# A change to a kernel

A Trainium2 kernel in Tile for eight cores. Each change is traced through the code before it is run; then its result is given, and at the end why.

## The inputs

From the reference program:

~~~python
kernel_name = 'mk_cond_seq_d2_seqx_r2_caf0f7'
~~~

The reference program's inputs, by name, type and shape, before any split over the cores:

~~~text
x: bfloat16 [16, 512, 512]
cond_2048: bfloat16 [16, 1024]
mask_BxS_ff1: bfloat16 [16, 512]
mask_BxSx1_fk1: bfloat16 [16, 512, 1]
L0_cond_norm_w: bfloat16 [512]
L0_cond_norm_b: bfloat16 [512]
L0_cond_q_w: bfloat16 [512, 512]
L0_cond_q_b: bfloat16 [512]
L0_cond_k_w: bfloat16 [512, 512]
L0_cond_k_b: bfloat16 [512]
L0_cond_v_w: bfloat16 [512, 512]
L0_cond_v_b: bfloat16 [512]
L0_cond_emb_w: bfloat16 [1024, 1024]
L0_cond_emb_b: bfloat16 [1024]
L0_cond_sb_norm_w: bfloat16 [512]
L0_cond_sb_norm_b: bfloat16 [512]
L0_cond_out_w: bfloat16 [512, 512]
L0_cond_out_b: bfloat16 [512]
L1_cond_ln_w: bfloat16 [512]
L1_cond_ln_b: bfloat16 [512]
L1_cond_Wq: bfloat16 [512, 512]
L1_cond_bq: bfloat16 [512]
L1_cond_Wk: bfloat16 [512, 512]
L1_cond_bk: bfloat16 [512]
L1_cond_Wv: bfloat16 [512, 512]
L1_cond_bv: bfloat16 [512]
L1_cond_W_emb: bfloat16 [1024, 1024]
L1_cond_b_emb: bfloat16 [1024]
L1_cond_ln2_w: bfloat16 [512]
L1_cond_ln2_b: bfloat16 [512]
L1_cond_W_out: bfloat16 [512, 512]
L1_cond_b_out: bfloat16 [512]
~~~

## The kernel

This version passes the check below.

~~~python
import numpy as np
import concourse.bass as bass
import concourse.tile as tile
from concourse import mybir
from concourse.libnrt import ArmIdentity, get_dma_mask_from_physical
F32 = mybir.dt.float32
BF = mybir.dt.bfloat16
ALU = mybir.AluOpType
ACTF = mybir.ActivationFunctionType
ENG = mybir.EngineType
AX = mybir.AxisListType
P = 128
T = 512
D = 512
NT = 4
KT = 4
H0, L0D = 16, 32
EPS = 1e-5
NB = 2
CORES = 8
def input_shard_spec():
    a = ("core_a", "core_b", "hbm")
    return {
        "x": (a, None, None),
        "cond_2048": (a, None),
        "mask_BxS_ff1": (a, None),
        "mask_BxSx1_fk1": (a, None, None),
    }
def _phys_of_rank(arm, rank):
    want = arm.logical - arm.logical % 8 + rank
    base = int(arm) - int(arm) % 8
    for k in range(base, base + 8):
        other = ArmIdentity(k, n=128)
        if other.logical == want:
            return other.pa
    raise AssertionError("rank not on this chip")
class Kern:
    def __init__(self, tc, ins, outs):
        self.tc, self.nc, self.ins, self.out = tc, tc.nc, ins, outs[0]
    def load(self):
        nc, ins = self.nc, self.ins
        c = self.const
        self.xs = [c.tile([P, NT, D], BF, name=f"x{b}") for b in range(NB)]
        src = [ins["x"][b].rearrange("(t p) d -> p t d", p=P) for b in range(NB)]
        self.W = {}
        for n in ("L0_cond_q_w", "L0_cond_k_w", "L0_cond_v_w", "L0_cond_out_w",
                  "L1_cond_Wq", "L1_cond_Wk", "L1_cond_Wv", "L1_cond_W_out"):
            self.W[n] = c.tile([P, KT, D], BF, name="w_" + n)
        for n in ("L0_cond_emb_w", "L1_cond_W_emb"):
            self.W[n] = c.tile([P, 8, 2 * D], BF, tag="emb", name="w_" + n)
        def ld(eng, n):
            eng.dma_start(out=self.W[n][:], in_=ins[n].rearrange("(k p) o -> p k o", p=P))
        self.rows = [c.tile([32, P], BF, name="rows0"), c.tile([P, P], BF, name="rows1")]
        self.col = {}
        self.nrows = [0, 0]
        def row(eng, i, key, ap, n):
            at = self.nrows[i]
            eng.dma_start(out=self.rows[i][at : at + n, :], in_=ap)
            self.col[key] = (i, at, n)
            self.nrows[i] += n
        def vec(n):
            return ins[n].rearrange("(k p) -> k p", p=P)
        for t in (0, 2):
            nc.sync.dma_start(out=self.xs[0][:, t : t + 2, :], in_=src[0][:, t : t + 2, :])
        for n in ("L0_cond_norm_w", "L0_cond_norm_b", "L0_cond_q_b", "L0_cond_k_b"):
            row(nc.scalar, 0, n, vec(n), 4)
        ld(nc.sync, "L0_cond_q_w")
        row(nc.gpsimd, 0, "mask0", ins["mask_BxS_ff1"].rearrange("b (t p) -> (b t) p", p=P), 8)
        ld(nc.sync, "L0_cond_k_w")
        ld(nc.sync, "L0_cond_v_w")
        self.brow = {}
        def br(eng, n):
            self.brow[n] = c.tile([P, D], BF, name="br_" + n)
            eng.dma_start(out=self.brow[n][:], in_=ins[n].rearrange("(o d) -> o d", o=1).broadcast_to([P, D]))
        br(nc.scalar, "L0_cond_v_b")
        nc.sync.dma_start(out=self.xs[1][:], in_=src[1])
        def rows_late():
            row(nc.sync, 1, "cond", ins["cond_2048"].rearrange("b (k p) -> (b k) p", p=P), 16)
            for n, k in (("L0_cond_sb_norm_w", 4), ("L0_cond_sb_norm_b", 4), ("L0_cond_emb_b", 8),
                         ("L1_cond_ln_w", 4), ("L1_cond_ln_b", 4), ("L1_cond_bq", 4),
                         ("L1_cond_ln2_w", 4), ("L1_cond_ln2_b", 4), ("L1_cond_b_emb", 8)):
                row(nc.sync, 1, n, vec(n), k)
            row(nc.sync, 1, "mask1", ins["mask_BxSx1_fk1"].rearrange("b (t p) o -> (b t) (p o)", p=P), 8)
        def weights_late():
            ld(nc.sync, "L0_cond_emb_w")
            br(nc.sync, "L0_cond_out_b")
            for n in ("L0_cond_out_w", "L1_cond_Wk", "L1_cond_Wv", "L1_cond_Wq"):
                ld(nc.sync, n)
            br(nc.sync, "L1_cond_bv")
            br(nc.sync, "L1_cond_b_out")
            ld(nc.sync, "L1_cond_W_out")
            ld(nc.sync, "L1_cond_W_emb")
        self.rows_late, self.weights_late = rows_late, weights_late
    def consts(self):
        nc, c = self.nc, self.const
        self.ident = c.tile([P, P], BF, name="ident")
        nc.gpsimd.memset(self.ident[:], 0.0)
        nc.gpsimd.affine_select(out=self.ident[:], in_=self.ident[:], compare_op=ALU.not_equal, fill=1.0,
                                base=0, pattern=[[-1, P]], channel_multiplier=1)
        self.ones = c.tile([1, P], BF, name="ones")
        nc.gpsimd.memset(self.ones[:], 1.0)
        self.onec = c.tile([P, 1], BF, name="onec")
        nc.gpsimd.memset(self.onec[:], 1.0)
        self.mhalf = c.tile([P, 8], F32, name="mhalf")
        nc.gpsimd.memset(self.mhalf[:], -0.5)
        self.att_bd = []
        for i in range(NB):
            t = c.tile([P, 4, P], BF, name=f"attbd{i}")
            nc.gpsimd.memset(t[:], 0.0)
            self.att_bd.append(t)
        self.hones = c.tile([P, 2], BF, name="hones")
        nc.gpsimd.memset(self.hones[:], 0.0)
        nc.gpsimd.memset(self.hones[0:64, 0:1], 1.0)
        nc.gpsimd.memset(self.hones[64:128, 1:2], 1.0)
        self.cols = [c.tile([P, P], F32, name=f"cols{i}") for i in range(2)]
    def make_cols(self, i):
        nc, n = self.nc, self.nrows[i]
        pt = self.ps.tile([P, P], BF, tag="g", name=f"pt_rows{i}")
        nc.tensor.transpose(pt[:, :n], self.rows[i][:n, :], self.ident[:n, :n])
        nc.vector.tensor_copy(self.cols[i][:, :n], pt[:, :n])
    def C(self, key, i=None, n=1):
        w, at, cnt = self.col[key]
        if i is None:
            return self.cols[w][:, at : at + cnt]
        return self.cols[w][:, at + i : at + i + n]
    def mask_prep(self, m):
        nc, c = self.nc, self.const
        t = c.tile([P, 8], F32, name="t_" + m)
        nc.vector.tensor_scalar(t[:], self.C(m), -1.0, 1e6, ALU.add, ALU.mult)
        e, w = self.ew[m], self.mw[m]
        nc.scalar.activation(e[:], t[:], ACTF.Exp)
        nc.vector.tensor_tensor(w[:], e[:], self.C(m), ALU.mult)
    def cond_prep(self):
        nc, c = self.nc, self.const
        u = c.tile([P, 16], F32, name="u_c")
        nc.vector.tensor_scalar(u[:], self.C("cond"), 0.5, None, ALU.mult)
        th = c.tile([P, 16], F32, name="th_c")
        nc.scalar.activation(th[:], u[:], ACTF.Tanh)
        nc.vector.scalar_tensor_tensor(self.scT[:], th[:], 1.0, u[:], ALU.add, ALU.mult)
    LAT = 0.17
    INF = 1e9
    def op(self, eng, dur, ready, fn):
        at = ready + self.LAT
        if eng == "T":
            at = max(at, self.tpe)
            self.tpe = at + dur
        else:
            iv = self.busy[eng]
            for a, e in iv:
                if e <= at:
                    continue
                if a - at >= dur:
                    break
                at = max(at, e)
            iv.append((at, at + dur))
            iv.sort()
        self.ops.append((at, len(self.ops), fn))
        return at + dur
    def probe(self, eng, dur, ready):
        at = ready + self.LAT
        for a, e in self.busy[eng]:
            if e <= at:
                continue
            if a - at >= dur:
                break
            at = max(at, e)
        return at + dur
    def take(self, tag):
        pool = self.gslots() if tag == "g" else self.slots[tag]
        i = min(range(len(pool)), key=lambda k: pool[k])
        at = pool[i]
        assert at < self.INF, tag
        pool[i] = self.INF
        return pool, i, at
    def gslots(self):
        if self.att_left == 0 and min(self.slots["sc"]) < min(self.slots["g"]):
            return self.slots["sc"]
        return self.slots["g"]
    def gtile(self, sl, shape, dt, name):
        if sl[0] is self.slots["sc"]:
            return self.tile(self.pss, shape, dt, "sc", name)
        return self.tile(self.ps, shape, dt, "g", name)
    @staticmethod
    def free(slot, at):
        slot[0][slot[1]] = at
    def need(self, *tags):
        for tag in tags:
            while min(self.slots[tag]) >= self.INF:
                yield "t", tag
    def spawn(self, prio, gen):
        self.threads.append([prio, len(self.threads), gen, 0.0, "g", None])
    def advance(self):
        while self.threads:
            best = None
            for th in self.threads:
                prio, n, gen, ready, slot, key = th
                if key is not None and key[0] == "t":
                    ready = min(self.slots[key[1]])
                    if ready >= self.INF:
                        continue
                elif key is not None:
                    if key[1] not in self.done:
                        continue
                    ready = max(ready, self.done[key[1]])
                if slot == "sc":
                    ready = max(ready, sorted(self.slots["sc"])[1])
                elif slot == "g":
                    ready = max(ready, min(self.gslots()))
                k = (0, prio, n) if ready + self.LAT <= self.tpe + 0.02 else (1, ready, prio)
                if best is None or k < best[0]:
                    best = (k, th)
            th = best[1]
            try:
                r = next(th[2])
            except StopIteration:
                self.threads.remove(th)
                continue
            th[3], th[4], th[5] = 0.0, "-", None
            if isinstance(r, tuple) and r[0] in ("w", "t"):
                th[5] = r
            elif isinstance(r, tuple):
                th[3], th[4] = r
            else:
                th[3], th[4] = r, "g"
    def emit(self, lo, hi):
        for at, n, fn in sorted((o for o in self.ops if lo <= o[0] < hi), key=lambda o: o[:2]):
            fn()
    class Lazy:
        def __init__(self, make):
            self.make, self.t = make, None
        def __getitem__(self, k):
            if self.t is None:
                self.t = self.make()
            return self.t[k]
    def tile(self, pool, shape, dt, tag, name, **kw):
        return self.Lazy(lambda: pool.tile(shape, dt, tag=tag, name=name, **kw))
    def wtile(self, shape, dt, tag, name):
        return self.tile(self.work, shape, dt, tag, name, bufs=len(self.slots[tag]))
    def emb(self, L, ready):
        nc, c = self.nc, self.const
        wn, bn, gn, sn = (("L0_cond_emb_w", "L0_cond_emb_b", "L0_cond_sb_norm_w", "L0_cond_sb_norm_b"),
                          ("L1_cond_W_emb", "L1_cond_b_emb", "L1_cond_ln2_w", "L1_cond_ln2_b"))[L]
        yield ready
        sl = self.take("g")
        pe = self.gtile(sl, [P, 8, 2], F32, f"pe{L}")
        rhs = self.scT[:].rearrange("p (b k) -> p k b", b=2)
        def mm(j):
            for k in range(8):
                nc.tensor.matmul(pe[:, j, :], self.W[wn][:, k, j * P : (j + 1) * P], rhs[:, k, :],
                                 start=(k == 0), stop=(k == 7))
        r = max(ready, sl[2])
        for j in range(8):
            r = self.op("T", 0.22, r if j == 0 else 0, lambda j=j: mm(j))
            if j % 2 == 1:
                yield 0.0, "-"
        e = c.tile([P, 8, 2], F32, name=f"e{L}")
        half = c.tile([P, 4, 2], F32, name=f"half{L}")
        G = c.tile([P, 4, 2], F32, name=f"G{L}")
        S = c.tile([P, 4, 2], F32, name=f"S{L}")
        def col(key, n):
            return self.C(key).rearrange("p (j o) -> p j o", o=1).broadcast_to([P, n, 2])
        v = nc.vector
        r = self.op("D", 0.1, r, lambda: v.tensor_tensor(e[:], pe[:], col(bn, 8), ALU.add))
        self.free(sl, r)
        r = self.op("D", 0.08, r, lambda: v.tensor_scalar(half[:], e[:, 0:4, :], 1.0, 0.5, ALU.add, ALU.mult))
        self.op("D", 0.08, r, lambda: v.tensor_tensor(G[:], half[:], col(gn, 4), ALU.mult))
        r = self.op("D", 0.08, r, lambda: v.tensor_tensor(S[:], half[:], col(sn, 4), ALU.mult))
        r = self.op("D", 0.08, r, lambda: v.scalar_tensor_tensor(S[:], e[:, 4:8, :], 0.5, S[:], ALU.mult, ALU.add))
        self.GS[L] = (G, S)
        self.done["emb", L] = r
    def ln(self, src, ts, name, ready):
        nc = self.nc
        n = len(ts)
        yield from self.need("z")
        sl = self.take("z")
        mv = self.tile(self.small, [P, 2, 2], F32, "mv", f"mv_{name}")
        rs = self.tile(self.small, [P, 2], F32, "rs", f"rs_{name}")
        z = self.wtile([P, 2, D], BF, "z", f"z_{name}")
        r = 0
        for i, t in enumerate(ts):
            st = self.tile(self.small, [P, 6], F32, "st", f"st_{name}{t}")
            r1 = self.op("D", 0.6, ready[i], lambda st=st, t=t: nc.vector.bn_stats(st[:], src[:, t, :]))
            r1 = self.op("D", 0.08, r1, lambda st=st, i=i: nc.vector.bn_aggr(mv[:, i, :], st[:]))
            r = max(r, r1)
        def rstd():
            nc.gpsimd.tensor_scalar(rs[:, :n], mv[:, :n, 1], EPS, None, ALU.add)
            nc.gpsimd.tensor_tensor(rs[:, :n], rs[:, :n], self.mhalf[:, 0:n], ALU.pow)
        r = self.op("P", 1.0, r, rstd)
        rz = []
        for i, t in enumerate(ts):
            at = max(r, sl[2])
            e = "P" if self.probe("P", 1.54, at) < self.probe("D", 0.33, at) else "D"
            eng = nc.gpsimd if e == "P" else nc.vector
            rz.append(self.op(e, 1.54 if e == "P" else 0.33, at, lambda i=i, t=t, eng=eng: eng.tensor_scalar(
                z[:, i, :], src[:, t, :], mv[:, i, 0:1], rs[:, i : i + 1], ALU.subtract, ALU.mult)))
        self.rz = (z, sl, max(rz))
    def affine(self, eng, out, in_, w, b):
        nc = self.nc
        if eng == "A":
            nc.scalar.activation(out, in_, ACTF.Identity, scale=w, bias=b)
        else:
            nc.vector.tensor_scalar(out, in_, w, b, ALU.mult, ALU.add)
    def xpose(self, z, zs, n, name, r):
        nc = self.nc
        sl = self.take("g")
        pt = self.gtile(sl, [P, KT, n * P], BF, f"pt_{name}")
        def tr(k):
            for i in range(n):
                nc.tensor.transpose(pt[:, k, i * P : (i + 1) * P], z[:, i, k * P : (k + 1) * P], self.ident[:])
        r = max(r, sl[2])
        ends = []
        for k in range(KT):
            ends.append(self.op("T", 0.07 * n, r if k == 0 else 0, lambda k=k: tr(k)))
        self.free(zs, ends[-1])
        return pt, ends[-1], sl
    def to_xT(self, src, ts, wn, bn, xT, name, ready):
        yield from self.ln(src, ts, name, ready)
        rz = self.rz
        yield rz[2]
        self.to_xT2(rz, ts, wn, bn, xT, name)
    def to_xT2(self, rz, ts, wn, bn, xT, name):
        n, t0 = len(ts), ts[0] * P
        z, zs, r = rz
        pt, end, sl = self.xpose(z, zs, n, name, r)
        r = 0
        da, dd = 0.27 + 0.09 * n, 0.06 + 0.13 * n
        for k in range(KT):
            e = "A" if self.probe("A", da, end) < self.probe("D", dd, end) else "D"
            r = max(r, self.op(e, da if e == "A" else dd, end, lambda k=k, e=e: self.affine(
                e, xT[:, k, t0 : t0 + n * P], pt[:, k, :], self.C(wn, k), self.C(bn, k))))
        self.free(sl, r)
        self.rx = r
    def proj(self, lhs, rhs, n, name, ready, more=None):
        nc = self.nc
        sl = self.take("g")
        pt = self.gtile(sl, [P, 512], F32, name)
        def mm():
            for k in range(KT):
                nc.tensor.matmul(pt[:, :n], lhs(k), rhs(k), start=(k == 0), stop=(k == KT - 1 and more is None))
        idle = max(ready, sl[2]) - max(self.tpe, sl[2] + self.LAT) - 0.3
        if n == 512 and idle > 0.5:
            w = self.W["L0_cond_q_w"]
            def keep():
                for i in range(min(8, int(idle / 0.27))):
                    nc.tensor.matmul(pt[:, :n], self.ident[:], w[:, 0, :n], start=True, stop=True)
            self.op("T", idle, sl[2], keep)
        end = self.op("T", 0.06 + 1.03 * n / 512, max(ready, sl[2]), mm)
        if more is not None:
            end = self.op("T", 0.27, more[1], lambda: more[0](pt))
        return pt, end, sl
    def front0(self, b):
        nc = self.nc
        yield from self.need("xT")
        xs_, qs, ks, vs = (self.take(t) for t in ("xT", "QT", "KT", "V"))
        xT = self.wtile([P, KT, T], BF, "xT", f"xT0_{b}")
        QT = self.wtile([P, 4, T], BF, "QT", f"QT{b}")
        KTt = self.wtile([P, 4, T], BF, "KT", f"KT{b}")
        V = self.wtile([P, NT, H0, 33], BF, "V", f"V0_{b}")
        self.q0[b] = (QT, KTt, V, qs, ks, vs)
        rx = 0
        zs = []
        for ts in ([0, 1], [2, 3]):
            yield from self.ln(self.xs[b], ts, f"a{b}{ts[0]}", [2.5 + 0.4 * (t // 2) for t in ts] if b == 0 else [10.5, 10.5])
            zs.append(self.rz)
        if b == 0:
            sl = self.take("g")
            self.free(sl, self.op("D", 0.4, 5.5, self.prep0))
        for ts, rz in zip(([0, 1], [2, 3]), zs):
            yield rz[2]
            self.to_xT2(rz, ts, "L0_cond_norm_w", "L0_cond_norm_b", xT, f"a{b}{ts[0]}")
            rx = max(rx, self.rx)
        def ew(t):
            nc.gpsimd.tensor_copy(V[:, t, :, 32:33], self.ew["mask0"][:, b * 4 + t : b * 4 + t + 1].rearrange("p (a o) -> p a o", a=1).broadcast_to([P, H0, 1]))
        def qk(g):
            for i, (dst, wn, bn) in enumerate(((QT, "L0_cond_q_w", "L0_cond_q_b"), (KTt, "L0_cond_k_w", "L0_cond_k_b"))):
                yield max(rx, 7.8 + 1.7 * i)
                pq, end, sl = self.proj(lambda k, wn=wn: self.W[wn][:, k, g * P : (g + 1) * P], lambda k: xT[:, k, :], T, f"pq{b}{g}", max(rx, 7.8 + 1.7 * i))
                e = "A" if self.probe("A", 0.57, end) < self.probe("D", 0.66, end) else "D"
                def evac(e=e, dst=dst, pq=pq, bn=bn):
                    if e == "A":
                        nc.scalar.activation(dst[:, g, :], pq[:], ACTF.Identity, bias=self.C(bn, g))
                    else:
                        nc.vector.tensor_scalar(dst[:, g, :], pq[:], self.C(bn, g), None, ALU.add)
                r = self.op(e, 0.57 if e == "A" else 0.66, end, evac)
                self.free(sl, r)
                self.done["qk", b, g] = max(r, self.done.get(("q", b, g), 0))
                if i == 0:
                    self.done["q", b, g] = r
                    del self.done["qk", b, g]
        def v(t):
            yield from self.need("bm")
            s = self.mw["mask0"][:, b * 4 + t : b * 4 + t + 1]
            bs = self.take("bm")
            bm = self.wtile([P, D], BF, "bm", f"bm0_{b}{t}")
            rb = self.op("P", 0.14, 7.5, lambda: ew(t))
            rb = self.op("P", 1.54, max(bs[2], 9.7), lambda: nc.gpsimd.tensor_scalar(bm[:], self.brow["L0_cond_v_b"][:], s, None, ALU.mult))
            rw = max(rx, 11.2)
            yield rw
            pv, end, sl = self.proj(lambda k: xT[:, k, t * P : (t + 1) * P], lambda k: self.W["L0_cond_v_w"][:, k, :], T, f"pv{b}{t}", rw)
            r = self.op("D", 0.66, max(end, rb), lambda: nc.vector.scalar_tensor_tensor(
                V[:, t, :, 0:32], pv[:].rearrange("p (h l) -> p h l", h=H0), s,
                bm[:].rearrange("p (h l) -> p h l", h=H0), ALU.mult, ALU.add))
            self.free(sl, r)
            self.free(bs, r)
            self.done["v", b, t] = r
            self.rv = end
        yield from qk(0)
        for t in range(NT):
            yield from v(t)
            if t == 1:
                yield from qk(1)
        for g in range(2, 4):
            yield from qk(g)
        self.free(xs_, self.tpe)
    def att0(self, b):
        nc = self.nc
        yield "w", ("qk", b, 0)
        QT, KTt, V, qs, ks, vs = self.q0[b]
        yield from self.need("y")
        ysl = self.take("y")
        y = self.wtile([P, NT, D], BF, "y", f"y0_{b}")
        self.y0[b] = (y, ysl)
        pend = []
        def av(half, g, prs, r):
            sl = self.take("g")
            py = self.gtile(sl, [P, 2, 4, 33], F32, f"py{b}{g}{half}")
            def mm():
                for j in range(2):
                    for rr in range(4):
                        for mt in range(NT):
                            nc.tensor.matmul(py[:, j, rr, :], prs[mt // 2][0][:, rr, mt % 2, j * P : (j + 1) * P], V[:, mt, 4 * g + rr, :],
                                             start=(mt == 0), stop=(mt == NT - 1))
            end = self.op("T", 0.9, max(r, sl[2]), mm)
            for pr, ps in prs:
                self.free(ps, end)
            rd = self.rcp[b][:, (half * 4 + g) * 8 : (half * 4 + g) * 8 + 8].rearrange("p (j r o) -> p j r o", j=2, o=1)
            e = self.op("D", 0.12, end, lambda: nc.vector.reciprocal(rd, py[:, :, :, 32:33]))
            e = self.op("D", 0.34, e, lambda: nc.vector.tensor_tensor(
                y[:, half * 2 : half * 2 + 2, g * P : (g + 1) * P].rearrange("p j (r l) -> p j r l", r=4),
                py[:, :, :, 0:32], rd.broadcast_to([P, 2, 4, 32]), ALU.mult))
            self.free(sl, e)
            if g == 3:
                self.done["y0", b, half] = e
            return end
        for half in range(2):
            q0 = half * 256
            for g in range(4):
                if half == 0:
                    yield "w", ("qk", b, g)
                rq = self.done["qk", b, g]
                prs, r = [], 0
                for mp in range(2):
                    yield from self.need("pr")
                    yield max(rq, min(self.slots["pr"])), "sc"
                    yield from self.need("pr")
                    psl = self.take("pr")
                    pr = self.tile(self.pp, [P, 4, 2, 256], BF, "probs", f"probs{b}{g}{half}{mp}")
                    prs.append((pr, psl))
                    s0, s1 = self.take("sc"), self.take("sc")
                    sc = [self.tile(self.pss, [P, 2, 2, 256], F32, "sc", f"sc{b}{g}{half}{mp}{i}") for i in range(2)]
                    def mm(mp=mp, sc=sc, g=g, q0=q0):
                        for j in range(2):
                            mt = 2 * mp + j
                            for rr in range(4):
                                rows = slice(32 * rr, 32 * rr + 32)
                                nc.tensor.matmul(sc[rr // 2][:, rr % 2, j, :], KTt[rows, g, mt * P : (mt + 1) * P], QT[rows, g, q0 : q0 + 256], start=True, stop=True)
                    end = self.op("T", 0.65, max(rq, s0[2], s1[2]), mm)
                    for i, sl in enumerate((s0, s1)):
                        r = self.op("A", 0.905, max(end, psl[2]), lambda i=i, pr=pr, sc=sc: nc.scalar.activation(
                            pr[:, 2 * i : 2 * i + 2, :, :], sc[i][:], ACTF.Exp))
                        self.free(sl, r)
                    if mp == 0 and pend:
                        if half == 0 and g == 1:
                            yield "w", ("v", b, 3)
                        p = pend.pop()
                        ra = max(p[3], self.done["v", b, 3])
                        yield ra
                        av(p[0], p[1], p[2], ra)
                pend.append((half, g, prs, r))
        p = pend.pop()
        yield p[3]
        end = av(*p)
        for sl in (qs, ks, vs):
            self.free(sl, end)
        self.att_left -= 1
    def post(self, L, b, y, ry, xb, dst, ts, name):
        nc = self.nc
        wn = ("L0_cond_out_w", "L1_cond_W_out")[L]
        n = len(ts)
        yield from self.ln(y, ts, f"p{name}", ry)
        z, zs, r = self.rz
        yield "w", ("emb", L)
        r = max(r, self.done["emb", L])
        G, S = self.GS[L]
        yield from self.need("hT", "th")
        yield r
        yield from self.need("hT", "th")
        hs, ths = self.take("hT"), self.take("th")
        pt, end, sl = self.xpose(z, zs, n, f"p{name}", r)
        hT = self.wtile([P, KT, 2 * P], BF, "hT", f"hT{name}")
        th = self.wtile([P, KT, 2 * P], BF, "th", f"th{name}")
        w = n * P
        rr = []
        for k in range(KT):
            da, dd = 0.27 + 0.09 * n, 0.06 + 0.13 * n
            e = "A" if self.probe("A", 2 * da, end) < self.probe("D", dd, end) else "D"
            rd = self.op(e, da if e == "A" else dd, max(end, hs[2]), lambda k=k, e=e: self.affine(
                e, hT[:, k, :w], pt[:, k, :], G[:, k, b : b + 1], S[:, k, b : b + 1]))
            ra = self.op("A", 0.27 + 0.09 * n, max(end, ths[2]), lambda k=k: nc.scalar.activation(
                th[:, k, :w], pt[:, k, :], ACTF.Tanh, scale=G[:, k, b : b + 1], bias=S[:, k, b : b + 1]))
            rr.append(max(ra, rd))
        self.free(sl, max(rr))
        r = 0
        for kk in (0, 2):
            r = max(r, self.op("D", 0.06 + 0.27 * n, max(rr[kk : kk + 2]), lambda kk=kk: nc.vector.scalar_tensor_tensor(
                th[:, kk : kk + 2, :w], th[:, kk : kk + 2, :w], 1.0, hT[:, kk : kk + 2, :w], ALU.add, ALU.mult)))
        self.free(hs, r)
        for i, t in enumerate(ts):
            yield r
            at = max(r, self.tpe) + 1.3
            byact = self.probe("A", 0.49, at + 0.25) < self.probe("D", 0.62, at)
            xr = self.xready[L, b]
            po, end, sl = self.proj(lambda k, i=i: th[:, k, i * P : (i + 1) * P], lambda k: self.W[wn][:, k, :], 512, f"po{name}{t}", r,
                                    (lambda po, t=t: nc.tensor.matmul(po[:], self.ident[:], xb[:, t, :], start=False, stop=True), xr) if byact else None)
            if byact:
                e = self.op("A", 0.49, end, lambda po=po, t=t: nc.scalar.copy(dst[:, t, :], po[:]))
            else:
                e = self.op("D", 0.62, max(end, xr), lambda po=po, t=t: nc.vector.tensor_tensor(dst[:, t, :], po[:], xb[:, t, :], ALU.add))
            self.free(sl, e)
            self.done["x", L, b, t] = e
        self.free(ths, end)
    def addbias(self, src, bn, ts, dst, r):
        e = r
        for t in ts:
            e = self.op("P", 1.11, r, lambda t=t: self.nc.gpsimd.tensor_tensor(dst[:, t, :], src[:, t, :], self.brow[bn][:], ALU.add))
        return e
    def mid(self, b, ts):
        nc = self.nc
        half = ts[-1] // 2
        yield "w", ("y0", b, half)
        if b not in self.x1:
            self.x1[b] = self.wtile([P, NT, D], BF, "x1", f"x1_{b}")
        x1 = self.x1[b]
        r = self.done["y0", b, half]
        self.xready[0, b] = max(self.xready.get((0, b), 0), self.addbias(self.xs[b], "L0_cond_out_b", ts, self.xs[b], 26.0))
        y, ysl = self.y0[b]
        yield from self.post(0, b, y, [r] * len(ts), self.xs[b], x1, ts, f"0{b}{ts[0]}")
        if ts[-1] == 3:
            self.free(ysl, self.tpe)
        if b not in self.st:
            yield from self.need("xT", "KT", "QT", "V")
            st = self.st[b] = {}
            for k, tag, shape in (("xT", "xT", [P, KT, T]), ("EK", "KT", [P, NT, D]), ("EQ", "QT", [P, 4, T]), ("V", "V", [P, NT, 4, 129])):
                st[k] = self.wtile(shape, BF, tag, f"{k}1_{b}")
                st["s", k] = self.take(tag)
        st = self.st[b]
        rs = max(st["s", k][2] for k in ("xT", "EK", "EQ", "V"))
        xT, EK, V, EQ = st["xT"], st["EK"], st["V"], st["EQ"]
        rx1 = [max(self.done["x", 0, b, t], rs) for t in ts]
        yield from self.to_xT(x1, ts, "L1_cond_ln_w", "L1_cond_ln_b", xT, f"l1{b}{ts[0]}", rx1)
        rx = self.rx
        self.xready[1, b] = max(self.xready.get((1, b), 0), self.addbias(x1, "L1_cond_b_out", ts, x1, rx))
        n, t0 = len(ts) * P, ts[0] * P
        for t in ts:
            s = self.mw["mask1"][:, b * 4 + t : b * 4 + t + 1]
            yield rx
            pk, end, sl = self.proj(lambda k, t=t: xT[:, k, t * P : (t + 1) * P], lambda k: self.W["L1_cond_Wk"][:, k, :], 512, f"pk1{b}{t}", rx)
            e1 = self.op("A", 0.48, end, lambda pk=pk, t=t: nc.scalar.activation(EK[:, t, :], pk[:], ACTF.Exp))
            self.free(sl, e1)
            yield rx
            self.op("P", 0.14, max(rs, rx - 3.0), lambda t=t: nc.gpsimd.tensor_copy(
                V[:, t, :, 128:129], self.ew["mask1"][:, b * 4 + t : b * 4 + t + 1].rearrange("p (a o) -> p a o", a=1).broadcast_to([P, 4, 1])))
            pv, end, sl = self.proj(lambda k, t=t: xT[:, k, t * P : (t + 1) * P], lambda k: self.W["L1_cond_Wv"][:, k, :], 512, f"pv1{b}{t}", rx,
                                    (lambda pv: nc.tensor.matmul(pv[:], self.ones[0:1, :], self.brow["L1_cond_bv"][0:1, :], start=False, stop=True), 0))
            byact = self.probe("A", 0.52, end) < self.probe("D", 0.66, end)
            def evac(pv=pv, t=t, s=s, byact=byact):
                src = pv[:].rearrange("p (h l) -> p h l", h=4)
                if byact:
                    nc.scalar.activation(V[:, t, :, 0:128], src, ACTF.Copy, scale=s)
                else:
                    nc.vector.tensor_scalar(V[:, t, :, 0:128], src, s, None, ALU.mult)
            e2 = self.op("A" if byact else "D", 0.52 if byact else 0.66, end, evac)
            self.free(sl, e2)
            self.done["kv1", b, t] = max(e1, e2)
        rf = 0
        for g in range(4):
            yield rx
            pq, end, sl = self.proj(lambda k, g=g: self.W["L1_cond_Wq"][:, k, g * P : (g + 1) * P], lambda k: xT[:, k, t0 : t0 + n], n, f"pq1{b}{g}", rx)
            e = self.op("A", 0.27 + 0.09 * len(ts), end, lambda pq=pq, g=g: nc.scalar.activation(
                EQ[:, g, t0 : t0 + n], pq[:, :n], ACTF.Exp, bias=self.C("L1_cond_bq", g)))
            self.free(sl, e)
            rf = max(rf, e)
        st["left"] = st.get("left", NT) - len(ts)
        if st["left"] == 0:
            self.free(st["s", "xT"], end)
        yield rf
        sl = self.take("g")
        pd = self.gtile(sl, [P, 8 * len(ts)], F32, f"pd{b}{ts[0]}")
        def dens():
            for i, t in enumerate(ts):
                for q in range(4):
                    nc.tensor.matmul(pd[:, 8 * i + 2 * q : 8 * i + 2 * q + 2], EQ[:, q, t * P : (t + 1) * P], self.hones[:], start=True, stop=True)
        end = self.op("T", 0.28 * len(ts), max(rf, sl[2]), dens)
        at = 64 + 8 * ts[0]
        rf = self.op("D", 0.1, end, lambda: nc.vector.reciprocal(self.rcp[b][:, at : at + 8 * len(ts)], pd[:]))
        self.free(sl, rf)
        for t in ts:
            self.done["f1", b, t] = rf
    def l1(self, b):
        nc = self.nc
        for t in range(NT):
            yield "w", ("kv1", b, t)
        st, bd = self.st[b], self.att_bd[b]
        r0 = max(self.done["kv1", b, t] for t in range(NT))
        e, rks = 0, []
        for q2 in range(2):
            yield r0
            sl = self.take("g")
            pa = self.gtile(sl, [P, 2, 129], F32, f"pa{b}{q2}")
            def mm(pa=pa, q2=q2):
                for j in range(2):
                    q = q2 * 2 + j
                    for t in range(NT):
                        nc.tensor.matmul(pa[:, j, :], st["EK"][:, t, q * P : (q + 1) * P], st["V"][:, t, q, :], start=(t == 0), stop=(t == NT - 1))
            end = self.op("T", 0.55, max(r0, sl[2]), mm)
            rk = self.rcp[b][:, 96 + 2 * q2 : 98 + 2 * q2].rearrange("p (j o) -> p j o", o=1)
            r1 = self.op("D", 0.1, end, lambda rk=rk, pa=pa: nc.vector.reciprocal(rk, pa[:, :, 128:129]))
            rks.append(r1)
            def bdw(hh, rk=rk, pa=pa, q2=q2):
                s = slice(64 * hh, 64 * hh + 64)
                nc.vector.tensor_tensor(bd[s, q2 * 2 : q2 * 2 + 2, 64 * hh : 64 * hh + 64], pa[s, :, 64 * hh : 64 * hh + 64],
                                        rk[s, :, :].broadcast_to([64, 2, 64]), ALU.mult)
            r2 = self.op("D", 0.21, r1, lambda f=bdw: f(0))
            r2 = max(r2, self.op("D", 0.21, r1, lambda f=bdw: f(1)))
            self.free(sl, r2)
            e = max(e, r2)
        for k in ("EK", "V"):
            self.free(st["s", k], end)
        self.done["bd", b] = e
        c = self.const
        rcp = self.rcp[b]
        cnt = [c.tile([P, 1], BF, name=f"cnt{b}{i}") for i in range(2)]
        flag = c.tile([1, 1], mybir.dt.int32, name=f"flag{b}")
        def count(i, w, r):
            ok = c.tile([P, w.stop - w.start], F32, name=f"ok{b}{i}")
            r = self.op("D", 0.15, r, lambda: nc.vector.tensor_scalar(ok[:], rcp[:, w], LO, None, ALU.is_ge))
            return self.op("D", 0.25, r, lambda: nc.vector.scalar_tensor_tensor(
                ok[:], rcp[:, w], HI, ok[:], ALU.is_le, ALU.mult, accum_out=cnt[i][:]))
        for t in range(NT):
            yield "w", ("f1", b, t)
        rq = max(self.done["f1", b, t] for t in range(NT))
        rc = max(count(1, slice(96, 100), max(rks)), count(0, slice(0, 96), rq))
        yield rc
        sl = self.take("g")
        pc = self.gtile(sl, [1, 1], F32, f"pc{b}")
        def total():
            for i in range(2):
                nc.tensor.matmul(pc[:], cnt[i][:], self.onec[:], start=(i == 0), stop=(i == 1))
        r = self.op("T", 0.1, max(rc, sl[2]), total)
        r = self.op("D", 0.1, r, lambda: nc.vector.tensor_scalar(flag[:], pc[:], NOK, None, ALU.is_lt))
        at = max(r, e, self.xready[1, b]) + 0.35
        for g in "DAP":
            self.busy[g].append((at, at + 0.5))
            self.busy[g].sort()
        self.tpe = max(self.tpe, at + 0.5)
        self.ops.append((r0, len(self.ops), lambda: self.tc.mark_branch_hint_location(
            f"guard{b}", "LikelyTaken", engines=[ENG.PE, ENG.DVE, ENG.Activation, ENG.Pool])))
        self.ops.append((at, len(self.ops), lambda: self.guard(b, flag)))
        self.free(sl, at + 0.5)
        self.done["ok", b] = at + 0.5
    def last(self, b, ts):
        nc = self.nc
        yield "w", ("ok", b)
        st, bd, x1, r0 = self.st[b], self.att_bd[b], self.x1[b], self.done["ok", b]
        if b not in self.y1:
            yield from self.need("y")
            if b not in self.y1:
                ysl = self.take("y")
                self.y1[b] = (self.wtile([P, NT, D], BF, "y", f"y1_{b}"), ysl)
        y, ysl = self.y1[b]
        ry = []
        for t in ts:
            r = 0
            for q2 in range(2):
                yield max(r0, ysl[2])
                sl = self.take("g")
                py = self.gtile(sl, [P, 2, P], F32, f"py1{b}{t}{q2}")
                def mm(py=py, t=t, q2=q2):
                    for j in range(2):
                        q = q2 * 2 + j
                        nc.tensor.matmul(py[:, j, :], st["EQ"][:, q, t * P : (t + 1) * P], bd[:, q, :], start=True, stop=True)
                end = self.op("T", 0.15, max(r0, sl[2], ysl[2]), mm)
                at = 64 + 8 * t + 4 * q2
                rq = self.rcp[b][:, at : at + 4].rearrange("p (q h o) -> p q h o", q=2, o=1)
                e = self.op("D", 0.34, end, lambda py=py, rq=rq, t=t, q2=q2: nc.vector.tensor_tensor(
                    y[:, t, q2 * 256 : q2 * 256 + 256].rearrange("p (q h l) -> p q h l", q=2, h=2),
                    py[:].rearrange("p q (h l) -> p q h l", h=2), rq.broadcast_to([P, 2, 2, 64]), ALU.mult))
                self.free(sl, e)
                r = max(r, e)
            ry.append(r)
        st["left2"] = st.get("left2", NT) - len(ts)
        if st["left2"] == 0:
            self.free(st["s", "EQ"], end)
        yield from self.post(1, b, y, ry, x1, x1, ts, f"1{b}{ts[0]}")
        st["left3"] = st.get("left3", NT) - len(ts)
        if st["left3"] == 0:
            self.free(ysl, self.tpe)
    def guard(self, b, flag):
        nc = self.nc
        bad = nc.values_load(flag[0:1, 0:1], min_val=0, max_val=1, skip_runtime_bounds_check_because="a comparison result")
        with self.tc.If(bad > 0, preferred_fallthrough_block=True, label=f"guard{b}"):
            with self.tc.tile_pool(name=f"slow{b}", bufs=1) as sp:
                self.slow(b, sp)
    def slow(self, b, sp):
        nc, v, W, ds, tc = self.nc, self.nc.vector, self.W, bass.ds, self.tc
        cnt = [0]
        def ps(shape, dt=F32):
            cnt[0] += 1
            return self.ps.tile(shape, dt, tag="g", name=f"sp{b}_{cnt[0]}")
        def sb(shape, dt, tag):
            cnt[0] += 1
            return sp.tile(shape, dt, tag=tag, name=f"ss{b}_{cnt[0]}")
        def col(key, i):
            w, at, n = self.col[key]
            return self.cols[w][:, ds(i + at, 1)]
        def ln(src):
            mv, st, rs = sb([P, 2], F32, "mv"), sb([P, 6], F32, "st"), sb([P, 1], F32, "rs")
            v.bn_stats(st[:], src)
            v.bn_aggr(mv[:], st[:])
            nc.gpsimd.tensor_scalar(rs[:], mv[:, 1:2], EPS, None, ALU.add)
            nc.gpsimd.tensor_tensor(rs[:], rs[:], self.mhalf[:, 0:1], ALU.pow)
            z = sb([P, D], BF, "z")
            v.tensor_scalar(z[:], src, mv[:, 0:1], rs[:, 0:1], ALU.subtract, ALU.mult)
            return z
        def xpose(z, dst, w, c):
            pt = ps([P, KT, P], BF)
            for k in range(KT):
                nc.tensor.transpose(pt[:, k, :], z[:, k * P : (k + 1) * P], self.ident[:])
            if w is None:
                v.tensor_copy(dst, pt[:])
                return
            for k in range(KT):
                v.tensor_scalar(dst(k), pt[:, k, :], w(k), c(k), ALU.mult, ALU.add)
        def mask_row(ap):
            raw = sb([P, T], BF, "pw")
            nc.sync.dma_start(out=raw[:], in_=ap.broadcast_to([P, T]))
            m = sb([P, T], F32, "mrow")
            v.tensor_scalar(m[:], raw[:], -1.0, 1e6, ALU.add, ALU.mult)
            return m
        def value(xT, w, br, m):
            V = sb([P, NT, D], BF, "V")
            with tc.For_i(0, NT, 1) as t:
                pv = ps([P, D])
                for k in range(KT):
                    nc.tensor.matmul(pv[:], xT[:, k, ds(t * P, P)], W[w][:, k, :], start=(k == 0), stop=(k == KT - 1))
                s = sb([P, 1, D], F32, "s")
                v.tensor_tensor(s[:, 0, :], pv[:], self.brow[br][:], ALU.add)
                v.tensor_scalar(V[:, ds(t, 1), :], s[:], col(m, t + b * 4), None, ALU.mult)
            return V
        def softmax_rows(s):
            mx, dn = sb([P, 1], F32, "mx"), sb([P, 1], F32, "dn")
            v.tensor_reduce(mx[:], s[:], axis=AX.X, op=ALU.max)
            v.tensor_scalar(s[:], s[:], mx[:, 0:1], None, ALU.subtract)
            p = sb([P, T], BF, "pw")
            nc.scalar.activation(p[:], s[:], ACTF.Exp)
            v.tensor_reduce(dn[:], p[:], axis=AX.X, op=ALU.add)
            v.reciprocal(dn[:], dn[:])
            return p, dn
        def normed(src, w, c):
            xT = sb([P, KT, T], BF, "xT")
            with tc.For_i(0, NT, 1) as t:
                xpose(ln(src[:, ds(t * D, D)]), lambda k: xT[:, k, ds(t * P, P)], lambda k: self.C(w, k), lambda k: self.C(c, k))
            return xT
        x = sb([P, NT * D], BF, "x")
        nc.sync.dma_start(out=x[:].rearrange("p (t d) -> p t d", t=NT), in_=self.ins["x"][b].rearrange("(t p) d -> p t d", p=P))
        xT = normed(x, "L0_cond_norm_w", "L0_cond_norm_b")
        V = value(xT, "L0_cond_v_w", "L0_cond_v_b", "mask0")
        mrow = mask_row(self.ins["mask_BxS_ff1"][b : b + 1, :])
        y = sb([P, NT, D], BF, "EK")
        hm = sb([P, 4], F32, "hm")
        nc.gpsimd.memset(hm[:], 0.0)
        for r in range(4):
            nc.gpsimd.memset(hm[32 * r : 32 * r + 32, r : r + 1], 1.0)
        qT, kT = sb([P, T], BF, "qT"), sb([P, T], BF, "kT")
        with tc.For_i(0, 4, 1) as g:
            for dst, wn, bn in ((qT, "L0_cond_q_w", "L0_cond_q_b"), (kT, "L0_cond_k_w", "L0_cond_k_b")):
                pq = ps([P, T])
                for k in range(KT):
                    nc.tensor.matmul(pq[:], W[wn][:, k, ds(g * P, P)], xT[:, k, :], start=(k == 0), stop=(k == KT - 1))
                v.tensor_scalar(dst[:], pq[:], col(bn, g), None, ALU.add)
            with tc.For_i(0, 4, 1) as r:
                with tc.For_i(0, NT, 1) as t:
                    qt = sb([P, P], BF, "qt")
                    v.tensor_scalar(qt[:], qT[:, ds(t * P, P)], hm[:, ds(r, 1)], None, ALU.mult)
                    sc = ps([P, T])
                    nc.tensor.matmul(sc[:], qt[:], kT[:], start=True, stop=True)
                    s = sb([P, T], F32, "s")
                    v.tensor_tensor(s[:], sc[:], mrow[:], ALU.add)
                    p, dn = softmax_rows(s)
                    pT = sb([P, KT, P], BF, "pT")
                    xpose(p, pT[:], None, None)
                    py = ps([P, 1, 32])
                    for k in range(KT):
                        nc.tensor.matmul(py[:, 0, :], pT[:, k, :], V[:, k, ds(g * P + r * 32, 32)], start=(k == 0), stop=(k == KT - 1))
                    v.tensor_scalar(y[:, ds(t, 1), ds(g * P + r * 32, 32)], py[:], dn[:, 0:1], None, ALU.mult)
        G, S = self.GS[0]
        yf = y[:].rearrange("p t d -> p (t d)")
        with tc.For_i(0, NT, 1) as t:
            hT = sb([P, KT, P], BF, "hT")
            xpose(ln(yf[:, ds(t * D, D)]), lambda k: hT[:, k, :], lambda k: G[:, k, b : b + 1], lambda k: S[:, k, b : b + 1])
            th = sb([P, KT, P], BF, "pT")
            nc.scalar.activation(th[:], hT[:], ACTF.Tanh)
            v.scalar_tensor_tensor(th[:], th[:], 1.0, hT[:], ALU.add, ALU.mult)
            po = ps([P, D])
            for k in range(KT):
                nc.tensor.matmul(po[:], th[:, k, :], W["L0_cond_out_w"][:, k, :], start=(k == 0), stop=(k == KT - 1))
            s = sb([P, D], F32, "s")
            v.tensor_tensor(s[:], po[:], self.brow["L0_cond_out_b"][:], ALU.add)
            v.tensor_tensor(x[:, ds(t * D, D)], s[:], x[:, ds(t * D, D)], ALU.add)
        xT = normed(x, "L1_cond_ln_w", "L1_cond_ln_b")
        bo = self.brow["L1_cond_b_out"][:].rearrange("p (o d) -> p o d", o=1)
        v.tensor_tensor(self.x1[b][:, :, :], x[:].rearrange("p (t d) -> p t d", t=NT), bo.broadcast_to([P, NT, D]), ALU.add)
        V = value(xT, "L1_cond_Wv", "L1_cond_bv", "mask1")
        mrow = mask_row(self.ins["mask_BxSx1_fk1"][b].rearrange("t o -> o t"))
        EK = sb([P, NT, D], BF, "EK")
        with tc.For_i(0, 4, 1) as g:
            pk = ps([P, T])
            for k in range(KT):
                nc.tensor.matmul(pk[:], W["L1_cond_Wk"][:, k, ds(g * P, P)], xT[:, k, :], start=(k == 0), stop=(k == KT - 1))
            s = sb([P, T], F32, "s")
            v.tensor_tensor(s[:], pk[:], mrow[:], ALU.add)
            p, dn = softmax_rows(s)
            v.tensor_scalar(p[:], p[:], dn[:, 0:1], None, ALU.mult)
            xpose(p, EK[:, :, ds(g * P, P)], None, None)
        bq = sb([P, D], BF, "qT")
        nc.sync.dma_start(out=bq[:], in_=self.ins["L1_cond_bq"].rearrange("(o d) -> o d", o=1).broadcast_to([P, D]))
        bd = self.att_bd[b][:].rearrange("p q l -> p (q l)")
        with tc.For_i(0, 4, 1) as q:
            pa = ps([P, P])
            for t in range(NT):
                nc.tensor.matmul(pa[:], EK[:, t, ds(q * P, P)], V[:, t, ds(q * P, P)], start=(t == 0), stop=(t == NT - 1))
            for hh in range(2):
                rows = slice(64 * hh, 64 * hh + 64)
                v.tensor_copy(bd[rows, ds(q * P + 64 * hh, 64)], pa[rows, rows])
        with tc.For_i(0, NT, 1) as t:
            pq = ps([P, D])
            for k in range(KT):
                nc.tensor.matmul(pq[:], xT[:, k, ds(t * P, P)], W["L1_cond_Wq"][:, k, :], start=(k == 0), stop=(k == KT - 1))
            s = sb([P, 8, 64], F32, "s")
            v.tensor_tensor(s[:], pq[:].rearrange("p (h l) -> p h l", h=8), bq[:].rearrange("p (h l) -> p h l", h=8), ALU.add)
            mx, dn = sb([P, 8, 1], F32, "mx8"), sb([P, 8, 1], F32, "dn8")
            v.tensor_reduce(mx[:, :, 0], s[:], axis=AX.X, op=ALU.max)
            v.tensor_tensor(s[:], s[:], mx[:].broadcast_to([P, 8, 64]), ALU.subtract)
            nc.scalar.activation(s[:], s[:], ACTF.Exp)
            v.tensor_reduce(dn[:, :, 0], s[:], axis=AX.X, op=ALU.add)
            v.reciprocal(dn[:], dn[:])
            p = sb([P, D], BF, "pw")
            v.tensor_tensor(p[:].rearrange("p (h l) -> p h l", h=8), s[:], dn[:].broadcast_to([P, 8, 64]), ALU.mult)
            xpose(p, self.st[b]["EQ"][:, :, ds(t * P, P)], None, None)
        v.memset(self.rcp[b][:, 64:96], 1.0)
    def send(self, cc, si, b, ts):
        tc, nc = self.tc, self.nc
        res, recv = self.res[b], self.recv[si]
        t0, n = ts[0], len(ts)
        sem = cc.sems[si]
        ov = self.out.rearrange("(r b) t d -> b r t d", b=NB)
        for arm in tc.SwitchCoreId([ENG.Pool, ENG.SP], n=128):
            rank = arm.logical % 8
            dst = _phys_of_rank(arm, 0)
            if rank == 0:
                inc = 0
                for r in range(1, 8):
                    src = _phys_of_rank(arm, r)
                    inc += bin(get_dma_mask_from_physical(src.phys, dst.phys)).count("1")
                if not self.waited:
                    cc.wait_entry_barrier(synchronizes=[recv[:]])
                cc.wait_inc(sem, inc, acquire=[recv[:]])
                rows = slice(t0 * P, (t0 + n) * P)
                nc.sync.dma_start(out=ov[b, 0, rows, :].rearrange("(t p) d -> p t d", p=P), in_=res[:, t0 : t0 + n, :])
                nc.sync.dma_start(out=ov[b, 1:8, rows, :], in_=recv[:])
            else:
                cc.remote_dma(recv[rank - 1].rearrange("(t p) d -> p t d", p=P), res[:, t0 : t0 + n, :], remote_sem=sem, pid=dst.pnc,
                              routing_id=dst.rid, dma_engine_mask=get_dma_mask_from_physical(arm.pa.phys, dst.phys))
        self.waited = True
    def run(self):
        tc, nc = self.tc, self.nc
        with tc.tile_pool(name="const", bufs=1) as self.const, \
             tc.tile_pool(name="work", bufs=2) as self.work, \
             tc.tile_pool(name="pp", bufs=5) as self.pp, \
             tc.tile_pool(name="small", bufs=8) as self.small, \
             tc.tile_pool(name="dram", bufs=1, space=bass.MemoryType.DRAM) as dram, \
             tc.tile_pool(name="pss", bufs=3, space=bass.MemoryType.PSUM) as self.pss, \
             tc.tile_pool(name="ps", bufs=2, space=bass.MemoryType.PSUM) as self.ps:
            self.ry, self.x1, self.st, self.y0, self.y1, self.q0, self.xready = {}, {}, {}, {}, {}, {}, {}
            self.GS = {}
            self.ew, self.mw = ({m: self.const.tile([P, 8], F32, name=f"{k}_{m}") for m in ("mask0", "mask1")} for k in ("ew", "mw"))
            self.busy = {e: [] for e in "DAP"}
            self.ops = []
            self.slots = {k: [0.0] * n for k, n in dict(g=2, sc=3, pr=5, z=4, hT=3, th=3, y=3, xT=2, QT=3, KT=3, V=3, bm=2, x1=2).items()}
            self.done, self.threads, self.tpe, self.att_left = {}, [], 0.0, NB
            self.tiles = [[[0, 1], [2, 3]], [[0, 1], [2, 3]]]
            sets = [(0, [0, 1]), (0, [2, 3]), (1, [0]), (1, [1]), (1, [2]), (1, [3])]
            self.recv = [dram.tile([7, len(ts) * P, D], BF, name=f"recv{i}") for i, (b, ts) in enumerate(sets)]
            self.rcp = [self.const.tile([P, 100], F32, name=f"rcp{b}") for b in range(NB)]
            self.waited = False
            with tc.collective(replica_groups=[list(range(8))], shared_outs=[r[:] for r in self.recv], sems=len(sets)) as cc:
                self.load()
                self.consts()
                self.rows_late()
                self.weights_late()
                def prep0():
                    self.make_cols(0)
                    self.mask_prep("mask0")
                self.prep0 = prep0
                pw = self.ps.tile([P, 512], F32, tag="g", name="pwarm")
                for i in range(26):
                    nc.tensor.matmul(pw[:, 0:128], self.ident[:], self.ident[:], start=True, stop=True)
                def setup():
                    yield 20.0
                    def prep():
                        self.make_cols(1)
                        self.mask_prep("mask1")
                        self.cond_prep()
                    self.scT = self.const.tile([P, 16], BF, name="scT")
                    sl = self.take("g")
                    r = self.op("T", 0.1, max(20.0, sl[2]), prep)
                    self.free(sl, r + 0.4)
                    yield from self.emb(0, 27.0)
                    yield from self.emb(1, self.tpe + 16.0)
                self.spawn(2, self.front0(0))
                self.spawn(0, self.att0(0))
                self.spawn(3, self.front0(1))
                self.spawn(1, self.att0(1))
                self.spawn(4, setup())
                for b in range(NB):
                    for ts in self.tiles[b]:
                        self.spawn(5 + b, self.mid(b, ts))
                    self.spawn(5 + b, self.l1(b))
                    for ts in self.tiles[b] if b == 0 else [[t] for t in range(NT)]:
                        self.spawn(5 + b + 0.1 * ts[0], self.last(b, ts))
                self.advance()
                self.res = self.x1
                for i, (b, ts) in enumerate(sets):
                    self.op("P", 0.4, max(self.done["x", 1, b, t] for t in ts), lambda i=i, b=b, ts=ts: self.send(cc, i, b, ts))
                with tc.manual_schedule(engines={ENG.PE, ENG.DVE, ENG.Activation, ENG.Pool}):
                    self.emit(0, 1e9)
                if PRINT:
                    import collections
                    for e in "DAP":
                        print(e, round(sum(b - a for a, b in self.busy[e]), 1))
                    print("model end", max(o[0] for o in self.ops), {k: round(v, 1) for k, v in self.done.items() if k[0] in ("x", "y0", "qk", "bd", "emb")})
PRINT = False
LO, HI = 1e-20, 1e20
NOK = 100 * P - 0.5
def kernel(tc, ins, outs):
    Kern(tc, ins, outs).run()
~~~

## The check

Each version is built for the chip and then run in the instruction-level simulator with its race detector on. The run must end, and the outputs must be finite and agree with the reference within bounds. A version can fail by a data race, a semaphore race, a deadlock, NaN or inf, wrong values, a read of memory that it has not written, or a refusal by the build. The simulator fills memory that was never written with NaN and refuses most reads of bytes that still belong to an earlier tile. Tile gives a tile its slot at its first write; tiles of one tag take their slots in the order in which the code first writes them, while other ready work may be reordered; a deadlock over slots is found when the kernel is built.

## Change 1, to the kernel above

~~~diff
--- before.py
+++ after.py
@@ -934,10 +934,10 @@
                 self.spawn(4, setup())
                 for b in range(NB):
                     for ts in self.tiles[b]:
-                        self.spawn(5 + b, self.mid(b, ts))
-                    self.spawn(5 + b, self.l1(b))
+                        self.spawn(5 - 0.5 * b, self.mid(b, ts))
+                    self.spawn(5 - 0.5 * b, self.l1(b))
                     for ts in self.tiles[b] if b == 0 else [[t] for t in range(NT)]:
-                        self.spawn(5 + b + 0.1 * ts[0], self.last(b, ts))
+                        self.spawn(7 - b + 0.1 * ts[0], self.last(b, ts))
                 self.advance()
                 self.res = self.x1
                 for i, (b, ts) in enumerate(sets):
~~~

### Trace

1. The diff has one hunk, three altered arguments.
   - `self.spawn(5 - 0.5 * b, self.mid(b, ts))`: priority 5 for b=0 as before, 4.5 for b=1 (was 6).
   - `self.spawn(5 - 0.5 * b, self.l1(b))`: the same two values.
   - `self.spawn(7 - b + 0.1 * ts[0], self.last(b, ts))`: b=0 gives 7.0 and 7.2 (was 5.0, 5.2); b=1 gives 6.0 to 6.3 (unchanged).
   No tile, shape, semaphore or index changes. Among what can move are the order of `take`, the times in `self.ops`, and hence emission order and slot sequence.

2. What does priority decide? In `advance`, `k = (0, prio, n) if ready + self.LAT <= self.tpe + 0.02 else (1, ready, prio)`. It ranks threads that are already ready, and among the others it only breaks ties in `ready`. A thread waiting on `"w"` is skipped until its key is in `self.done`. So mid(1) cannot precede `("y0", 1, half)`, and `last(b)` cannot precede `("ok", b)`. Dependencies hold at any priority.

3. Can the threads block each other? z has 4 slots: four mids may each hold one while waiting at `yield "w", ("emb", L)`. `emb(0)` needs g, never z, and setup stays at 4, still ahead of 4.5. After it, `xpose` frees every z. hT and th have 3 each and are taken together; th is freed last, so a free th implies a free hT. No cycle is left.

4. y has 3 slots. y0_0 and y0_1 take two; y1_1 may now be third, ahead of y1_0. Does y1_0 then get one? `if ts[-1] == 3: self.free(ysl, self.tpe)` in mid(0) returns one, and mid(0) depends on no `last`. Could that free come before mid(0,[0,1]) has read y? Its `ln` reads are scheduled after half 0, ahead of the emb wait, and both mids of one b share a priority, so the change does not split them.

5. KT, QT and V have 3 each. Fronts 0 and 1 hold two, the first mid to arrive takes the third, and the other uses those freed at the end of att0(0). Could both mids of one b pass `if b not in self.st`? Only if `need` yields. att0(0), priority 0, frees its slots ahead of att0(1)'s final half, and both fronts' xT slots return when the fronts end, so `need` finds slots with finite times. `rs` carries those times into the first writes.

6. Shared names: `x1[b]`, `st[b]`, `rcp[b]`, `att_bd[b]` and `y1[b]` are all indexed by b. `left`, `left2` and `left3` count per b. For b=1 the four `last` threads recheck `if b not in self.y1` after `need`. Swapping the batches mixes none of these.

7. The guard. `slow` writes x1, bd, EQ and rcp. `l1` waits for all `kv1` and `f1`, and `at = max(r, e, self.xready[1, b]) + 0.35`; the `last` readers wait for `at + 0.5`. So fast writers come first and readers after, whichever batch is first.

8. Can `slow` get its `"g"` slots? The pool `ps` has 2. If `pc` sits in g, it has been read into `flag` ahead of the branch, so one slot is free. If `gslots` gave `pc` an sc slot, both g tiles might belong to projections whose evacuations are emitted after the guard, and the block would wait on later instructions. That needs an A or D backlog longer than about 0.7 µs past the total matmul. T cannot add work in between, since `self.tpe = max(self.tpe, at + 0.5)`. `emb(1)`, with `pe1` spread over yields, could hold one g across it. The printed lines permit the case but do not show that this order meets it. The exposure existed for both guards already; demoting `last` leaves less filler beside guard 1.

9. Sends: `self.op("P", 0.4, max(self.done["x", 1, b, t] ...` lets b=1 sets be emitted first. `self.waited` is set during emission, so the entry barrier goes with whichever set is first. Each set has its own `cc.sems[si]` and `recv[si]`, and all ranks share one program order.

10. `emb` weights share one slot: the L1 load waits on emb(0)'s matmuls. emb(1) still follows emb(0), and nothing ahead of `last` needs it.

11. Weighing: dependencies, slot counts and per-batch state hold under the new order. The riskiest place is `slow`'s g slots at a guard, closed when `pc` is in g and otherwise only by short evacuation backlogs. A pass is forecast, with a deadlock over g slots as the remaining chance.

Verdict before the run: it passes the check (chance of passing: 70 in 100).

### Result

The version deadlocked.

~~~text
concourse.bass_interp.DeadlockException: Deadlock detected!
Tile sp0_7_2704 (needed by I-2676, BassTileConditionalBlock from kernel.py::711) is waiting for a slot of tag 'g' of pool 'ps' (bufs=2); only 1 of that tag's slots is held (by py1111_2659), but this control-flow block can't start until as many are free as its body uses.
If the tiles on a line above must be live at the same time, raise bufs= for their tag or give some of them another tag.
Core 0, ins I-3014, InstBNStatsAggregate from kernel.py::283 deadlocked waiting for instruction I-2676, BassTileConditionalBlock from kernel.py::711 to start in instruction I-3014
Core 0, ins I-3016, InstMatmult from kernel.py::691 deadlocked waiting for instruction I-2676, BassTileConditionalBlock from kernel.py::711 to start in instruction I-3016
Core 0, ins I-3017, InstMatmult from kernel.py::691 deadlocked waiting for instruction I-3016, InstMatmult from kernel.py::691 to start in instruction I-3017
Core 0, ins I-3018, InstTensorTensor from kernel.py::695 deadlocked waiting for instruction I-3014, InstBNStatsAggregate from kernel.py::283 to start in instruction I-3018
Core 0, ins I-3020, InstMatmult from kernel.py::691 deadlocked waiting for instruction I-2887, InstMatmult from kernel.py::738 to start in instruction I-3020
Core 0, ins I-3020, InstMatmult from kernel.py::691 deadlocked waiting for instruction I-2766, InstMatmult from kernel.py::789 to start in instruction I-3020
Core 0, ins I-3020, InstMatmult from kernel.py::691 deadlocked waiting for instruction I-3017, InstMatmult from kernel.py::691 to start in instruction I-3020
Core 0, ins I-3020, InstMatmult from kernel.py::691 deadlocked waiting for instruction I-2910, InstMatmult from kernel.py::755 to start in instruction I-3020
Core 0, ins I-3020, InstMatmult from kernel.py::691 deadlocked waiting for instruction I-2951, InstMatmult from kernel.py::738 to start in instruction I-3020
[cut]
~~~

## Trying a fix

Step 8 of the trace looked at this place but took one free `"g"` slot as enough. The message says that the block with `sp0_7`, the body of `slow(0)`, needs as many free as its body uses. Pool `ps` has 2, and one, held by `py1111`, stops it, so the body needs both. `py1111` belongs to `last(1, [1])`, q2=1. `l1` takes `at` from `r`, `e` and `xready` alone, so that tile's matmul can be emitted before guard 0 and its DVE multiply after it. The priorities `5 - 0.5 * b` and `7 - b + 0.1 * ts[0]` let batch 1's `last` run beside guard 0. The guard must come after every pending evacuation of a g tile. `pe1`, held over yields in `emb(1)`, is the same slip. The end of the message is cut.

~~~diff
--- before.py
+++ after.py
@@ -649,4 +649,5 @@
         for t in range(NT):
             yield "w", ("f1", b, t)
+        yield "w", ("emb", 1)
         rq = max(self.done["f1", b, t] for t in range(NT))
         rc = max(count(1, slice(96, 100), max(rks)), count(0, slice(0, 96), rq))
@@ -659,5 +660,6 @@
         r = self.op("T", 0.1, max(rc, sl[2]), total)
         r = self.op("D", 0.1, r, lambda: nc.vector.tensor_scalar(flag[:], pc[:], NOK, None, ALU.is_lt))
-        at = max(r, e, self.xready[1, b]) + 0.35
+        self.free(sl, r)
+        at = max(r, e, self.xready[1, b], *self.slots["g"]) + 0.35
         for g in "DAP":
             self.busy[g].append((at, at + 0.5))
~~~

Once `emb(1)` is done, no thread holds a g slot across a yield, so both entries of `self.slots["g"]` are finite. Each is at or past the last evacuation, and `at` follows both; `self.tpe` keeps later matmuls behind the guard. `emb(1)` waits on no guard, so the new wait closes no cycle. The remaining risk is the moved order: the y slots, or a fault in the swapped batches that the deadlock hid. That weighs less than the closed fault. Chance of passing: 80 in 100.

The patched version passed the check.

The run confirms that the deadlock is gone for the check, with the new priorities kept; the patched version was not run on a chip. It is a cure: the evacuations keep their work and are ordered ahead of the guard. The price is a later guard: it waits for those evacuations, and each guard now also waits for `emb(1)`. No run tested the two edits alone, so the need for that wait is not proven.

## Why change 1 failed

For a tag whose tiles in the body are all new, a conditional block starts only when as many slots are free as its body uses, and a tile whose release is kept behind the block cannot free one. The rule comes from the message. It decides here because `manual_schedule` keeps the DVE read behind the block. In the passing kernel `at` had no term for such tiles either; what likely protected it was that batch 1's `last`, ranked behind batch 0, had no tile open at guard 0.

On a chip. The build stops while the instructions are being ordered, so no program exists and nothing reaches a chip.

The trace in hindsight. Step 8 asked the right question, but took one free slot as enough: "so one slot is free". It feared only the case in which "both g tiles" are held. A backlog has to delay the evacuation of a single tile only, not of two.

Its line "demoting `last` leaves less filler beside guard 1" looked at the wrong guard. At guard 0 the swap can bring batch 1's `last`, at 6.0 to 6.3, whose `py` tiles have a DVE multiply of 0.34 after the matmul. That the printed `at` has no term for such slots could be seen before the run. The step's remark on `self.tpe = max(self.tpe, at + 0.5)` is true of later T work; the `py` matmul had already been placed. Its remark that `pe1` could hold one g slot across the guard was sound, and with one held slot enough it was a second way to the same fault. The patched version waits for `emb(1)` there.

Step 11 repeated the error in calling the place "closed when `pc` is in g".

To carry over. When a change of order puts other work beside a conditional block, count, for each pool tag that the block's body uses, the tiles not used in the body that are written before the block and released only behind it. The slots that they leave must be at least as many as the body uses. Here the body uses both, so no g tile may straddle the guard.
